# A change to a kernel

A Trainium2 kernel in raw Bass. Each change is traced through the code before it is run; then its result is given, and at the end why.

## The inputs

From the reference program:

~~~python
kernel_name = 'mk_rec_standalone_d1_rec_r8_511c1a'
~~~

The reference program's inputs, by name, type and shape:

~~~text
r_x_dense: float32 [512, 13]
r_x_sparse: int32 [512, 26]
L0_rec_emb_tables: float32 [26, 6250, 64]
L0_rec_w1: float32 [2002, 2002]
L0_rec_b1: float32 [2002]
L0_rec_w2: float32 [2002, 1]
L0_rec_b2: float32 [1]
~~~

## The kernel

This version passes the check below.

~~~python
from contextlib import ExitStack
import concourse.bass as bass
from concourse import mybir
ALU = mybir.AluOpType
ACT = mybir.ActivationFunctionType
AX = mybir.AxisListType
F32 = mybir.dt.float32
F32R = mybir.dt.float32r
I32 = mybir.dt.int32
U32 = mybir.dt.uint32
P = 128
BATCH, DENSE, FIELDS, VOCAB, K = 512, 13, 26, 6250, 64
PAIRS = FIELDS * (FIELDS - 1) // 2
HID = DENSE + FIELDS * K + PAIRS
BT = BATCH // P
Q = 32
WIDE = FIELDS // 4
LAST = WIDE
GROUPS_Z = WIDE + 1
ZT = FIELDS // 2
GROUP_TILES = [[2 * g, 2 * g + 1] for g in range(WIDE)] + [[ZT - 1]]
GROUP_GATHERS = [4] * WIDE + [2]
GROUP_ORDER = [LAST] + list(range(WIDE))
ARRIVALS = [(bt, g) for a in (0, 2) for g in GROUP_ORDER for bt in (a, a + 1)]
N_GATHERS = sum(GROUP_GATHERS[g] for _, g in ARRIVALS)
GROUP_OF = {t: g for g in range(GROUPS_Z) for t in GROUP_TILES[g]}
ROWS_G = FIELDS * FIELDS
HALF = FIELDS // 2
BLOCK_A = [9, 9, 7]
INNER = [n * HALF for n in BLOCK_A]
IT = len(BLOCK_A)
NT = ZT + IT
INNER_AT = [0, 0, DENSE]
ONES_AT = DENSE + INNER[-1]
KROWS = [P] * ZT + INNER[:-1] + [ONES_AT + 1]
INNER_TILES = list(range(ZT, NT))
CHUNKS = [[(0, 502), (502, 500)], [(1002, 500), (1502, 500)]]
HALF_AT = [0, 1002]
HALF_W = [1002, 1000]
CHUNK_COLS = [[slice(at - HALF_AT[h], at - HALF_AT[h] + width) for at, width in CHUNKS[h]] for h in (0, 1)]
HW = max(HALF_W)
BANK = 512
RAW = 5
HL = 7
ER = 5
PACE = 128
WARM = 15
GROUPS = P // 4
PER_BANK = 4
ROUNDS = GROUPS // PER_BANK
ORDER_Z = [t for g in GROUP_ORDER for t in GROUP_TILES[g]]
PIECES = ([("A", t, h) for g in GROUP_ORDER for h in (1, 0) for t in GROUP_TILES[g]]
          + [("A", t, h) for h in (0, 1) for t in INNER_TILES]
          + [("B1", t, 1) for t in ORDER_Z + INNER_TILES]
          + [("B2", t, 0) for t in ORDER_Z + INNER_TILES])
PIECE = {key: n for n, key in enumerate(PIECES)}
SLOT = {(0, 0, "all"): 0, (0, 1, "z"): 3, (1, 0, "all"): 1, (1, 1, "all"): 2, (0, 1, "inner"): 3,
        (2, 1, "z"): 0, (3, 1, "all"): 1, (2, 0, "all"): 2, (3, 0, "all"): 3, (2, 1, "inner"): 0}
AUX = {0: 3, 1: 3, 2: 0, 3: 0}
ET_PARTS = [(LAST, LAST + 1), (0, 2), (2, 4), (4, 5), (5, 6)]
GRAM_ROUNDS = [((bt,), rnd) for bt in (0, 1) for rnd in range(ROUNDS)] + [((2, 3), rnd) for rnd in range(ROUNDS)]
def cell_of(bt, t, h):
    if (bt, h) in ((0, 1), (2, 1)):
        return (bt, h, "inner" if t >= ZT else "z")
    return (bt, h, "all")
def is_first(bt, t, h):
    return t == (ZT if cell_of(bt, t, h)[2] == "inner" else ORDER_Z[0])
def is_last(bt, t, h):
    return t == (ORDER_Z[-1] if cell_of(bt, t, h)[2] == "z" else NT - 1)
def product(ph, t, h, bt):
    return ("product", PIECE[ph, t, h], bt)
def mixed(a, b, every=1):
    out, b = [], list(b)
    for n, item in enumerate(a):
        out.append(item)
        if b and n % every == every - 1:
            out.append(b.pop(0))
    return out + b
def make_todo():
    def a_group(g, bt):
        return [product("A", t, h, bt) for h in (1, 0) for t in GROUP_TILES[g]]
    def inner(ph, h, bt):
        return [product(ph, t, h, bt) for t in INNER_TILES]
    def gram(*bts):
        return [("gram", n) for n, r in enumerate(GRAM_ROUNDS) if r[0] == bts]
    todo = []
    for g in GROUP_ORDER[:-1]:
        todo += a_group(g, 0) + a_group(g, 1)
    p, q = a_group(GROUP_ORDER[-1], 0), a_group(GROUP_ORDER[-1], 1)
    g0, g1 = gram(0), gram(1)
    todo += [p[0], p[1], ("park", 0), p[2]] + g0[:2] + [p[3]] + g0[2:4] + q[:1] + g0[4:6] + q[1:2] + g0[6:]
    todo += [("bounce", 0)] + q[2:3] + g1[:2] + q[3:] + g1[2:] + [("bounce", 1)]
    todo += inner("A", 0, 0) + inner("A", 1, 0) + inner("A", 0, 1) + inner("A", 1, 1)
    def b_group(ph, h, g):
        return [product(ph, t, h, bt) for bt in (2, 3) for t in GROUP_TILES[g]]
    for g in GROUP_ORDER[:4]:
        todo += b_group("B1", 1, g)
    todo += b_group("B2", 0, LAST) + b_group("B1", 1, 3) + b_group("B2", 0, 0) + b_group("B1", 1, 4)
    todo += b_group("B2", 0, 1)
    last = b_group("B1", 1, 5)
    todo += last[:2] + [("park", 2)] + last[2:]
    rest = [s for g in (2, 3, 4, 5) for s in b_group("B2", 0, g)]
    todo += mixed(rest[:9], gram(2, 3)) + [("bounce", 2), ("bounce", 3)] + rest[9:]
    todo += inner("B1", 1, 2) + inner("B1", 1, 3)
    todo += inner("B2", 0, 2) + inner("B2", 0, 3)
    return todo
def et_halves(i, by):
    if by == "act":
        return (0, 1) if i == 3 else (0,)
    return () if i == 3 else (1,)
def landing(k):
    return 6.0 + 1.55 * sum(GROUP_GATHERS[g] for _, g in ARRIVALS[:k + 1])
def make_steps():
    todo = make_todo()
    order = []
    for s in todo:
        if s[0] == "product" and s[1] not in order:
            order.append(s[1])
    place = {n: m for m, n in enumerate(order)}
    left = {}
    for s in todo:
        if s[0] == "product":
            left[s[1]] = left.get(s[1], 0) + 1
    steps = []
    act = dve = pe = 0.0
    turned, crossed = 0, 0
    turned_at, x_at = {}, {}
    split = loaded = begun = 0
    freed, w_at = {}, {}
    copies, inners, evacs, drains = [], [], [], []
    evac_at, grams_done = {}, set()
    def emit(*step):
        steps.append(step)
    def load():
        nonlocal loaded
        while loaded < len(order) and (loaded < RAW or loaded - RAW < split):
            emit("load", loaded)
            loaded += 1
    def can_split():
        return split < len(order) and (split < HL or order[split - HL] in freed)
    def do_split():
        nonlocal split, act, dve
        start = max(act, freed.get(order[split - HL], 0.0) if split >= HL else 0.0)
        emit("split", split)
        act = start + 1.06
        dve = max(dve, act) + 1.23
        w_at[split] = dve
        split += 1
        load()
    def do_turn():
        nonlocal turned, dve
        bt, g = ARRIVALS[turned]
        while copies and copies[0][0] == bt - 2:
            do_copy()
        emit("turn", bt, g)
        dve = max(dve, landing(turned)) + 0.46
        turned_at[turned] = dve
        turned += 1
    def do_cross():
        nonlocal crossed, act, dve
        bt, g = ARRIVALS[crossed]
        emit("x", bt, g)
        act = max(act, turned_at[crossed]) + (1.5 if g == LAST else 0.45)
        dve = max(dve, act) + 0.45
        x_at[bt, g] = dve
        for part, (a, b) in enumerate(ET_PARTS):
            if g == b - 1:
                copies.extend((bt, part, i) for i in range(2 if a == LAST else 4))
        crossed += 1
    def copy_ready():
        return copies and (copies[0][0] < 2 or copies[0][0] - 2 in grams_done)
    def late():
        return 0.0 if len(copies) < 5 else 1.0
    def do_copy():
        nonlocal act, dve
        bt, part, i = copies.pop(0)
        emit("et", bt, part, i)
        wide = ET_PARTS[part][1] - ET_PARTS[part][0] > 1
        act += (0.65 if wide else 0.44) * len(et_halves(i, "act"))
        dve += (0.45 if wide else 0.33) * len(et_halves(i, "dve"))
    def do_evac():
        nonlocal act, dve
        n, ready = evacs.pop(0)
        emit("evac", n)
        both = 2 if len(GRAM_ROUNDS[n][0]) == 2 else 1
        act = max(act, ready) + 0.8 * both
        dve = max(dve, ready) + 0.8 * both
        evac_at[n] = max(act, dve)
    def do_inner():
        nonlocal act, dve
        bt, ready = inners.pop(0)
        emit("inner", bt)
        act = max(act, ready) + 0.75
        dve = max(dve, act) + 0.8
        x_at[bt, None] = dve
    def do_drain():
        nonlocal dve
        cell, ready = drains.pop(0)
        emit("drain", cell)
        dve = max(dve, ready) + (1.75 if cell[2] == "all" else 3.2)
    def background(until):
        while True:
            if inners and inners[0][1] <= act + 0.2 and act < until:
                do_inner()
            elif evacs and evacs[0][1] <= max(act, dve) + 0.2 and min(act, dve) < until:
                do_evac()
            elif crossed < turned and act < until:
                do_cross()
            elif drains and drains[0][1] <= dve and dve < until:
                do_drain()
            elif turned < len(ARRIVALS) and landing(turned) <= dve + 0.6 and dve < until:
                do_turn()
            elif can_split() and split <= begun + 3 and freed.get(order[split - HL], 0.0) <= act and act < until:
                do_split()
            elif copy_ready() and act < until + late() and dve < until + 1.5 + 0.5 * late():
                do_copy()
            elif can_split() and freed.get(order[split - HL], 0.0) <= act and max(act, dve) < until:
                do_split()
            else:
                return
    load()
    for s in todo:
        background(pe)
        if s[0] == "product":
            ph, t, h = PIECES[s[1]]
            bt = s[2]
            m = place[s[1]]
            begun = max(begun, m)
            if is_first(bt, t, h):
                while any(SLOT[c[0]] == SLOT[cell_of(bt, t, h)] for c in drains):
                    do_drain()
            if t < ZT:
                k = ARRIVALS.index((bt, GROUP_OF[t]))
                while turned <= k:
                    do_turn()
                while crossed <= k:
                    do_cross()
                key = (bt, GROUP_OF[t])
            else:
                while (bt, None) not in x_at:
                    do_inner()
                key = (bt, None)
            while split <= m:
                do_split()
            pe = max(pe, x_at[key] + 0.1, w_at[m] + 0.1) + 1.37
            emit(*s)
            left[s[1]] -= 1
            if left[s[1]] == 0:
                freed[s[1]] = pe
            if is_last(bt, t, h) and cell_of(bt, t, h)[2] != "z":
                drains.append((cell_of(bt, t, h), pe - 0.7))
        elif s[0] == "gram":
            bts, rnd = GRAM_ROUNDS[s[1]]
            if rnd == 0:
                while any(c[0] in bts for c in copies):
                    do_copy()
            while evacs and evacs[0][0] <= s[1] - (2 if len(bts) == 1 else 1):
                do_evac()
            back = s[1] - (2 if len(bts) == 1 else 1)
            pe = max(pe, evac_at.get(back, 0.0) + 0.1, max(act, dve) if rnd == 0 else 0.0) + 0.9 * len(bts)
            emit(*s)
            evacs.append((s[1], pe + 0.1))
            if rnd == ROUNDS - 1:
                grams_done.update(bts)
        elif s[0] == "bounce":
            while evacs:
                do_evac()
            emit(*s)
            inners.append((s[1], max(act, dve) + (6.2 if s[1] < 3 else 9.0)))
        elif s[0] == "park":
            while drains:
                do_drain()
            emit(*s)
            act = max(act, pe) + 0.65
            dve = max(dve, pe) + 0.75
    while drains:
        do_drain()
    return steps, order
STEPS, USED = make_steps()
RANK = {n: m for m, n in enumerate(USED)}
PRODUCTS = [s[1:] for s in STEPS if s[0] == "product"]
XS = [s for s in STEPS if s[0] in ("x", "inner")]
ETS = [s[1:] for s in STEPS if s[0] == "et"]
RELEASE = {}
ENDS = {}
for _n, _bt in PRODUCTS:
    _ph, _t, _h = PIECES[_n]
    if is_last(_bt, _t, _h):
        ENDS[_n, _bt] = cell_of(_bt, _t, _h)
for _n in USED:
    RELEASE[max(k for k, p in enumerate(PRODUCTS) if p[0] == _n)] = _n
RELEASED = [RELEASE[k] for k in sorted(RELEASE)]
CELL_ENDS = [k for k, p in enumerate(PRODUCTS) if p in ENDS]
ENDED = [ENDS[PRODUCTS[k]] for k in CELL_ENDS]
OWN_ENDS = [k for k in CELL_ENDS if k not in RELEASE]
DRAINS = [s[1] for s in STEPS if s[0] == "drain"]
PARKED = [(0, 1, "z"), (2, 1, "z")]
def released_count(n):
    return RELEASED.index(n) + 1
def split_count(bt, t):
    return XS.index(("x", bt, GROUP_OF[t]) if t < ZT else ("inner", bt)) + 1
def turned_count(bt, g):
    return ARRIVALS.index((bt, g)) + 1
def last_round(bt):
    return max(n for n, (bts, rnd) in enumerate(GRAM_ROUNDS) if bt in bts) + 1
def et_count(bt, by):
    return max(k for k, e in enumerate([e for e in ETS if et_halves(e[2], by)]) if e[0] == bt) + 1
def build(nc, dense_t, idx, base, emb, w1, w2, b2, out, gram_dram):
    with ExitStack() as ctx:
        def sb(name, shape, dt):
            return ctx.enter_context(nc.sbuf_tensor(name, shape, dt))
        def sem(name):
            return ctx.enter_context(nc.semaphore(name))
        x_idx = sb("x_idx", [P, N_GATHERS], I32)
        field_base = sb("field_base", [P, N_GATHERS], I32)
        wrap = sb("wrap", [P, N_GATHERS], F32)
        row_idx = sb("row_idx", [P, N_GATHERS], U32)
        ones = sb("ones", [P, P], F32)
        pace = sb("pace", [P, PACE], F32)
        warm = sb("warm", [P, 1], F32)
        E = sb("E", [P, ER, 4, K], F32)
        T = sb("T", [P, 2, WIDE, 2, P], F32)
        T6 = sb("T6", [P, 2, 2, 2, Q], F32)
        X24 = sb("X24", [P, 2, P], F32)
        ET = sb("ET", [P, GROUPS, 4, Q], F32)
        G = sb("G", [P, FIELDS, P], F32)
        x_in = sb("x_in", [P, BT, IT, P], F32)
        x_hi = sb("x_hi", [P, NT, BATCH], F32R)
        x_lo = sb("x_lo", [P, NT, BATCH], F32R)
        w_raw = sb("w_raw", [P, RAW, HW], F32)
        w_hi = sb("w_hi", [P, HL, HW], F32R)
        w_lo = sb("w_lo", [P, HL, HW], F32R)
        parked = sb("parked", [P, HALF_W[1]], F32)
        w2_all = sb("w2_all", [P, HID], F32)
        b2_all = sb("b2_all", [P, 1], F32)
        parts = sb("parts", [P, BT, 4], F32)
        logit = sb("logit", [P, BT], F32)
        result = sb("result", [P, BT], F32)
        slot = [ctx.enter_context(nc.psum_tensor(f"slot{n}", [P, 2 * BANK], F32)) for n in range(4)]
        idx_landed = sem("idx_landed")
        base_landed = sem("base_landed")
        idx_step = sem("idx_step")
        idx_ready = sem("idx_ready")
        consts_landed = sem("consts_landed")
        dense_landed = sem("dense_landed")
        ones_ready = sem("ones_ready")
        paced = sem("paced")
        table_ready = sem("table_ready")
        et_pad_ready = sem("et_pad_ready")
        ones_row_ready = sem("ones_row_ready")
        e_landed = [sem(f"e_landed{n}") for n in range(ER)]
        w_landed = [sem(f"w_landed{n}") for n in range(RAW)]
        turned = sem("turned")
        x24_ready = sem("x24_ready")
        et_by_act = sem("et_by_act")
        et_by_dve = sem("et_by_dve")
        x_hi_ready = sem("x_hi_ready")
        x_split = sem("x_split")
        w_hi_ready = sem("w_hi_ready")
        w_split = sem("w_split")
        piece_done = sem("piece_done")
        half_done = sem("half_done")
        cell_done = sem("cell_done")
        parked_act = sem("parked_act")
        parked_dve = sem("parked_dve")
        summed = sem("summed")
        drained = sem("drained")
        gram_done = sem("gram_done")
        g_copied_act = sem("g_copied_act")
        g_copied_dve = sem("g_copied_dve")
        g_stored = sem("g_stored")
        x_in_landed = [sem(f"x_in_landed{bt}") for bt in range(BT)]
        logit_ready = sem("logit_ready")
        result_ready = sem("result_ready")
        out_stored = sem("out_stored")
        emb_rows = emb.rearrange("f v k -> (f v) k")
        def w_source(m):
            ph, t, h = PIECES[USED[m]]
            return w_raw[0:KROWS[t], m % RAW, 0:HALF_W[h]]
        def w_parts(m):
            ph, t, h = PIECES[USED[m]]
            return (w_hi[0:KROWS[t], m % HL, 0:HALF_W[h]], w_lo[0:KROWS[t], m % HL, 0:HALF_W[h]])
        def x_group(bt, g):
            b = slice(bt * P, (bt + 1) * P)
            if g == LAST:
                return X24[:, bt % 2, :], x_hi[:, ZT - 1, b], x_lo[:, ZT - 1, b]
            return T[:, bt % 2, g], x_hi[:, 2 * g:2 * g + 2, b], x_lo[:, 2 * g:2 * g + 2, b]
        INNER_PARTS = [(KROWS[ZT], slice(0, IT - 1)), (KROWS[NT - 1], slice(IT - 1, IT))]
        def x_inner_parts(bt, rows, tiles):
            b = slice(bt * P, (bt + 1) * P)
            return [x[0:rows, ZT + tiles.start:ZT + tiles.stop, b] for x in (x_hi, x_lo)]
        def et_copy(bt, part, i, h):
            r = bt % 2
            a, b = ET_PARTS[part]
            to = ET[64 * r + Q * h:64 * r + Q * h + Q]
            if a == LAST:
                src = X24[64 * h + Q * i:64 * h + Q * i + Q, r, :].rearrange("k (j s) -> k j s", j=4)
                return to[:, :, :, 4 * WIDE + i].rearrange("k s j -> k j s"), src
            if b == a + 1:
                src = T[Q * i:Q * i + Q, r, a, h, :].rearrange("k (j s) -> k j s", j=4)
                return to[:, :, :, 4 * a + i].rearrange("k s j -> k j s"), src
            src = T[Q * i:Q * i + Q, r, a:b, h, :].rearrange("k g (j s) -> k g j s", j=4)
            at = to[:, :, :, 4 * a:4 * b].rearrange("k s j (g i) -> k g j s i", i=4)
            return at[:, :, :, :, i], src
        def gram_view(bt, s, bank):
            v = slot[AUX[bt]][Q * s:Q * s + FIELDS, bank * BANK:bank * BANK + PER_BANK * 4 * FIELDS]
            return v.rearrange("i (g s j) -> i g s j", g=PER_BANK, s=4)[:, :, s, :]
        def gram_place(r, s, rnd):
            v = G[Q * r:Q * r + FIELDS, :, Q * s + PER_BANK * rnd:Q * s + PER_BANK * (rnd + 1)]
            return v.rearrange("i j g -> i g j")
        def gram_banks(n):
            bts, rnd = GRAM_ROUNDS[n]
            return [(bt, rnd % 2 if len(bts) == 1 else b) for b, bt in enumerate(bts)]
        def cell_end(k):
            if k in RELEASE:
                return piece_done, released_count(RELEASE[k])
            return cell_done, OWN_ENDS.index(k) + 1
        block = ctx.enter_context(nc.Block())
        @block.sync
        def _(sp):
            sp.dma_start(x_idx[:], idx).then_inc(idx_landed, 16)
            for step in STEPS:
                if step[0] == "load":
                    m = step[1]
                    ph, t, h = PIECES[USED[m]]
                    if m == 3:
                        sp.wait_ge(e_landed[0], 16 * GROUP_GATHERS[ARRIVALS[0][1]])
                    if m >= RAW:
                        sp.wait_ge(w_split, m - RAW + 1)
                    sp.dma_start(w_source(m), w1[t, 0:KROWS[t], HALF_AT[h]:HALF_AT[h] + HALF_W[h]])\
                      .then_inc(w_landed[m % RAW], 16)
                if step == ("load", HL + RAW):
                    sp.dma_start(w2_all[:], w2.rearrange("n o -> (o n)").partition_broadcast(P))\
                      .then_inc(consts_landed, 16)
                    sp.dma_start(b2_all[:], b2.partition_broadcast(P)).then_inc(consts_landed, 16)
                if step[0] == "bounce":
                    bt = step[1]
                    r = bt % 2
                    sp.wait_ge(g_copied_act, last_round(bt))
                    sp.wait_ge(g_copied_dve, last_round(bt))
                    sp.dma_start(gram_dram[bt].rearrange("(i j) b -> i j b", i=FIELDS), G[Q * r:Q * r + FIELDS])\
                      .then_inc(g_stored, 16)
                    sp.wait_ge(g_stored, 16 * (bt + 1))
                    if bt == 0:
                        sp.wait_ge(ones_row_ready, 1)
                    a0 = 0
                    for m, n in enumerate(BLOCK_A):
                        flat = gram_dram[bt, (FIELDS + 1) * a0:(FIELDS + 1) * (a0 + n), :]
                        sp.dma_start(x_in[INNER_AT[m]:INNER_AT[m] + INNER[m], bt, m, :],
                                     flat.rearrange("(a d) b -> a d b", a=n)[:, 1:1 + HALF, :])\
                          .then_inc(x_in_landed[bt], 16)
                        a0 += n
            sp.wait_ge(result_ready, 1)
            sp.dma_start(out.rearrange("(p t) o -> p (t o)", t=BT), result[:]).then_inc(out_stored, 16)
            sp.wait_ge(out_stored, 16)
        @block.gpsimd
        def _(pool):
            nc.gpsimd.memset(ones[:], 1.0).then_inc(ones_ready, 1)
            nc.gpsimd.memset(ET[:, :, :, FIELDS:Q], 0.0).then_inc(et_pad_ready, 1)
            pool.wait_ge(idx_ready, 1)
            at = 0
            for k, (bt, g) in enumerate(ARRIVALS):
                if k >= ER:
                    pool.wait_ge(turned, k - ER + 1)
                for j in range(GROUP_GATHERS[g]):
                    nc.gpsimd.indirect_dma_start(
                        out=E[:, k % ER, j, :], out_offset=None, in_=emb_rows,
                        in_offset=bass.IndirectOffsetOnAxis(ap=row_idx[:, at:at + 1], axis=0))\
                      .then_inc(e_landed[k % ER], 16)
                    at += 1
                    nc.gpsimd.memset(pace[:], 0.0).then_inc(paced, 1)
                    pool.wait_ge(paced, at)
        @block.scalar
        def _(act):
            act.dma_start(field_base[:], base).then_inc(base_landed, 16)
            act.dma_start(x_in[0:DENSE, :, IT - 1, :], dense_t).then_inc(dense_landed, 16)
            act.wait_ge(ones_ready, 1)
            nc.scalar.activation(warm[:], ones[:, 0:1], ACT.Sigmoid).then_inc(table_ready, 1)
            for step in STEPS:
                if step[0] == "split":
                    m = step[1]
                    act.wait_ge(w_landed[m % RAW], 16 * (m // RAW + 1))
                    if m >= HL:
                        act.wait_ge(piece_done, released_count(USED[m - HL]))
                    nc.scalar.copy(w_parts(m)[0], w_source(m)).then_inc(w_hi_ready, 1)
                if step[0] == "x":
                    bt, g = step[1:]
                    act.wait_ge(turned, turned_count(bt, g))
                    src, hi, lo = x_group(bt, g)
                    if g == LAST:
                        for a in range(2):
                            for h in range(2):
                                to = X24[64 * h:64 * h + 64, bt % 2, :].rearrange("k (j a s) -> k j a s", j=2, a=2)
                                last = nc.scalar.copy(to[:, :, a, :], T6[64 * a:64 * a + 64, bt % 2, :, h, :])
                        last.then_inc(x24_ready, 1)
                        act.wait_ge(x24_ready, bt + 1)
                    nc.scalar.copy(hi, src).then_inc(x_hi_ready, 1)
                if step[0] == "et":
                    bt, part, i = step[1:]
                    if bt >= 2:
                        act.wait_ge(gram_done, last_round(bt - 2))
                    for h in et_halves(i, "act"):
                        to, src = et_copy(bt, part, i, h)
                        last = nc.scalar.copy(to, src)
                    last.then_inc(et_by_act, 1)
                if step[0] == "park":
                    act.wait_ge(half_done, ENDED.index((step[1], 1, "z")) + 1)
                    if step[1] == 2:
                        act.wait_ge(drained, 2 * (DRAINS.index((0, 1, "inner")) + 1))
                    nc.scalar.copy(parked[:, 0:500], slot[SLOT[step[1], 1, "z"]][:, 0:500]).then_inc(parked_act, 1)
                if step[0] == "evac":
                    act.wait_ge(gram_done, step[1] + 1)
                    rnd = GRAM_ROUNDS[step[1]][1]
                    for bt, b in gram_banks(step[1]):
                        if bt >= 2:
                            act.wait_ge(g_stored, 16 * (bt - 1))
                        for s in (0, 1):
                            last = nc.scalar.copy(gram_place(bt % 2, s, rnd), gram_view(bt, s, b))
                    last.then_inc(g_copied_act, 1)
                if step[0] == "inner":
                    bt = step[1]
                    act.wait_ge(x_in_landed[bt], 16 * IT)
                    if bt == 0:
                        act.wait_ge(dense_landed, 16)
                        act.wait_ge(ones_row_ready, 1)
                    for rows, tiles in INNER_PARTS:
                        last = nc.scalar.copy(x_inner_parts(bt, rows, tiles)[0], x_in[0:rows, bt, tiles, :])
                    last.then_inc(x_hi_ready, 1)
            act.wait_ge(logit_ready, 1)
            act.wait_ge(consts_landed, 32)
            nc.scalar.activation(result[:], logit[:], ACT.Sigmoid, bias=b2_all[:, 0:1]).then_inc(result_ready, 1)
        @block.vector
        def _(dve):
            dve.wait_ge(idx_landed, 16)
            nc.vector.tensor_scalar(wrap[:], x_idx[:], 0.0, float(VOCAB), ALU.is_lt, ALU.mult).then_inc(idx_step, 1)
            dve.wait_ge(idx_step, 1)
            nc.vector.scalar_tensor_tensor(out=wrap[:], in0=x_idx[:], scalar=float(VOCAB - 1), in1=wrap[:],
                                           op0=ALU.min, op1=ALU.add).then_inc(idx_step, 1)
            dve.wait_ge(idx_step, 2)
            dve.wait_ge(base_landed, 16)
            nc.vector.scalar_tensor_tensor(out=row_idx[:], in0=wrap[:], scalar=0.0, in1=field_base[:],
                                           op0=ALU.max, op1=ALU.add).then_inc(idx_ready, 1)
            nc.vector.memset(x_in[96:ONES_AT + 1, :, IT - 1, :], 1.0).then_inc(ones_row_ready, 1)
            landed = [0] * ER
            for step in STEPS:
                if step[0] == "split":
                    m = step[1]
                    dve.wait_ge(w_hi_ready, m + 1)
                    hi, lo = w_parts(m)
                    nc.vector.tensor_tensor(lo, w_source(m), hi.bitcast(F32), ALU.subtract).then_inc(w_split, 1)
                if step[0] == "turn":
                    bt, g = step[1:]
                    k = ARRIVALS.index((bt, g))
                    landed[k % ER] += 16 * GROUP_GATHERS[g]
                    dve.wait_ge(e_landed[k % ER], landed[k % ER])
                    if bt >= 2:
                        dve.wait_ge(et_by_act, et_count(bt - 2, "act"))
                    if g == LAST:
                        src = E[:, k % ER, 0:2, :].rearrange("p j (h c) -> p j h c", h=2)
                        nc.vector.transpose(T6[:, bt % 2], src).then_inc(turned, 1)
                    else:
                        src = E[:, k % ER].rearrange("p j (h c) -> p j h c", h=2)
                        to = T[:, bt % 2, g].rearrange("p h (j s) -> p j h s", j=4)
                        nc.vector.transpose(to, src).then_inc(turned, 1)
                if step[0] == "x":
                    bt, g = step[1:]
                    dve.wait_ge(x_hi_ready, XS.index(step) + 1)
                    src, hi, lo = x_group(bt, g)
                    nc.vector.tensor_tensor(lo, src, hi.bitcast(F32), ALU.subtract).then_inc(x_split, 1)
                if step[0] == "et" and et_halves(step[3], "dve"):
                    bt, part, i = step[1:]
                    if bt >= 2:
                        dve.wait_ge(gram_done, last_round(bt - 2))
                    to, src = et_copy(bt, part, i, 1)
                    nc.vector.tensor_copy(to, src).then_inc(et_by_dve, 1)
                if step[0] == "park":
                    sem_end, count = cell_end(CELL_ENDS[ENDED.index((step[1], 1, "z"))])
                    dve.wait_ge(sem_end, count)
                    nc.vector.tensor_copy(parked[:, 500:1000], slot[SLOT[step[1], 1, "z"]][:, BANK:BANK + 500])\
                      .then_inc(parked_dve, 1)
                if step[0] == "evac":
                    dve.wait_ge(gram_done, step[1] + 1)
                    rnd = GRAM_ROUNDS[step[1]][1]
                    for bt, b in gram_banks(step[1]):
                        if bt >= 2:
                            dve.wait_ge(g_stored, 16 * (bt - 1))
                        for s in (2, 3):
                            last = nc.vector.tensor_copy(gram_place(bt % 2, s, rnd), gram_view(bt, s, b))
                    last.then_inc(g_copied_dve, 1)
                if step[0] == "inner":
                    bt = step[1]
                    dve.wait_ge(x_hi_ready, XS.index(step) + 1)
                    for rows, tiles in INNER_PARTS:
                        hi, lo = x_inner_parts(bt, rows, tiles)
                        last = nc.vector.tensor_tensor(lo, x_in[0:rows, bt, tiles, :], hi.bitcast(F32), ALU.subtract)
                    last.then_inc(x_split, 1)
                if step[0] == "drain":
                    cell = step[1]
                    bt, h, part = cell
                    c = ENDED.index(cell)
                    if cell == DRAINS[0]:
                        dve.wait_ge(consts_landed, 32)
                    for q, (at, width) in enumerate(CHUNKS[h]):
                        if q == 0:
                            dve.wait_ge(half_done, c + 1)
                        else:
                            sem_end, count = cell_end(CELL_ENDS[c])
                            dve.wait_ge(sem_end, count)
                        acc = slot[SLOT[cell]][:, q * BANK:q * BANK + width]
                        if part == "inner":
                            n = PARKED.index((bt, h, "z"))
                            dve.wait_ge(parked_act, n + 1)
                            nc.vector.tensor_tensor(acc, acc, parked[:, q * 500:q * 500 + 500], ALU.add)\
                              .then_inc(summed, 1)
                            dve.wait_ge(summed, 2 * n + q + 1)
                        nc.vector.scalar_tensor_tensor(
                            out=acc, in0=acc, scalar=0.0, in1=w2_all[:, at:at + width], op0=ALU.max,
                            op1=ALU.mult, accum_out=parts[:, bt, 2 * h + q:2 * h + q + 1]).then_inc(drained, 1)
            dve.wait_ge(drained, 2 * len(DRAINS))
            nc.vector.tensor_reduce(logit[:], parts[:], AX.X, ALU.add).then_inc(logit_ready, 1)
        @block.tensor
        def _(pe):
            pe.wait_ge(ones_ready, 1)
            for n in range(WARM):
                nc.tensor.matmul(slot[0][:, 0:P], ones[:], ones[:], start=True, stop=True)
            used = {}
            k = 0
            for step in STEPS:
                if step[0] == "gram":
                    n = step[1]
                    bts, rnd = GRAM_ROUNDS[n]
                    if n == 0:
                        pe.wait_ge(parked_act, 1)
                        pe.wait_ge(parked_dve, 1)
                        pe.wait_ge(et_pad_ready, 1)
                    elif (bts, rnd) == ((2, 3), 0):
                        pe.wait_ge(parked_act, 2)
                        pe.wait_ge(parked_dve, 2)
                    back = 2 if len(bts) == 1 else 1
                    if n >= back:
                        pe.wait_ge(g_copied_act, n - back + 1)
                        pe.wait_ge(g_copied_dve, n - back + 1)
                    if rnd == 0:
                        pe.wait_ge(et_by_act, max(et_count(bt, "act") for bt in bts))
                        pe.wait_ge(et_by_dve, max(et_count(bt, "dve") for bt in bts))
                    for q in range(PER_BANK):
                        for bt, b in gram_banks(n):
                            r = bt % 2
                            e = ET[64 * r:64 * r + 64, PER_BANK * rnd + q]
                            at = BANK * b + q * 4 * FIELDS
                            last = nc.tensor.matmul(slot[AUX[bt]][:, at:at + 4 * FIELDS], e.rearrange("k s f -> k (s f)"),
                                                    e[:, :, 0:FIELDS], start=True, stop=True)
                    last.then_inc(gram_done, 1)
                if step[0] == "product":
                    n, bt = step[1:]
                    ph, t, h = PIECES[n]
                    cell = cell_of(bt, t, h)
                    s = SLOT[cell]
                    pe.wait_ge(w_split, RANK[n] + 1)
                    pe.wait_ge(x_split, split_count(bt, t))
                    first, end = is_first(bt, t, h), is_last(bt, t, h)
                    if first:
                        if cell[2] == "inner":
                            pe.wait_ge(g_copied_act, last_round(1 if bt == 0 else 3))
                            pe.wait_ge(g_copied_dve, last_round(1 if bt == 0 else 3))
                        elif s in used and used[s] in PARKED:
                            pe.wait_ge(parked_act, PARKED.index(used[s]) + 1)
                            pe.wait_ge(parked_dve, PARKED.index(used[s]) + 1)
                        elif s in used:
                            pe.wait_ge(drained, 2 * (DRAINS.index(used[s]) + 1))
                        used[s] = cell
                    hi, lo = w_parts(RANK[n])
                    xh = x_hi[0:KROWS[t], t, bt * P:(bt + 1) * P]
                    xl = x_lo[0:KROWS[t], t, bt * P:(bt + 1) * P]
                    for q, cols in enumerate(CHUNK_COLS[h]):
                        for m, (x, w) in enumerate(((xh, hi), (xh, lo), (xl, hi))):
                            last = nc.tensor.matmul(slot[s][:, q * BANK:q * BANK + CHUNKS[h][q][1]], x, w[:, cols],
                                                    start=(first and m == 0), stop=(end and m == 2))
                        if q == 0 and end:
                            last.then_inc(half_done, 1)
                    if k in RELEASE:
                        last.then_inc(piece_done, 1)
                    elif end:
                        last.then_inc(cell_done, 1)
                    k += 1
def kernel(r_x_dense, r_x_sparse, L0_rec_emb_tables, L0_rec_w1, L0_rec_b1, L0_rec_w2, L0_rec_b2):
    import numpy as np
    import concourse.bacc as bacc
    from concourse.bass_utils import run_bass_kernel_spmd
    cols, base = [], []
    for bt, g in ARRIVALS:
        for j in range(GROUP_GATHERS[g]):
            rows, fields = [], []
            for i in range(4):
                if g == LAST:
                    rows.append(4 * (Q * (2 * j + i // 2) + np.arange(Q)) + bt)
                    fields.append(np.full(Q, 4 * WIDE + i % 2))
                else:
                    rows.append(4 * (Q * j + np.arange(Q)) + bt)
                    fields.append(np.full(Q, 4 * g + i))
            rows, fields = np.concatenate(rows), np.concatenate(fields)
            cols.append(r_x_sparse[rows, fields])
            base.append(fields * VOCAB)
    idx = np.ascontiguousarray(np.stack(cols, axis=1))
    base = np.ascontiguousarray(np.stack(base, axis=1).astype(np.int32))
    dense_t = np.ascontiguousarray(r_x_dense.reshape(P, BT, DENSE).transpose(2, 1, 0))
    triu = {}
    for i in range(FIELDS):
        for j in range(i + 1, FIELDS):
            triu[i, j] = DENSE + FIELDS * K + len(triu)
    w_rows = np.zeros((NT, P), np.int64)
    for g in range(WIDE):
        for h in range(2):
            for i in range(4):
                w_rows[2 * g + h, Q * i:Q * i + Q] = DENSE + (4 * g + i) * K + Q * h + np.arange(Q)
    for h in range(2):
        for i in range(2):
            at = 64 * h + Q * i
            w_rows[ZT - 1, at:at + Q] = DENSE + (4 * WIDE + i) * K + Q * h + np.arange(Q)
    w_rows[NT - 1, 0:DENSE] = np.arange(DENSE)
    a0 = 0
    for m, n in enumerate(BLOCK_A):
        for a in range(n):
            for d in range(HALF):
                i, j = divmod((FIELDS + 1) * (a0 + a) + d + 1, FIELDS)
                w_rows[ZT + m, INNER_AT[m] + a * HALF + d] = triu[min(i, j), max(i, j)]
        a0 += n
    w_rows[NT - 1, ONES_AT] = HID
    w_tiles = np.ascontiguousarray(np.concatenate([L0_rec_w1, L0_rec_b1[None, :]], axis=0)[w_rows])
    arrays = {
        "dense_t": dense_t, "idx": idx, "base": base, "emb": np.ascontiguousarray(L0_rec_emb_tables),
        "w1": w_tiles, "w2": np.ascontiguousarray(L0_rec_w2), "b2": np.ascontiguousarray(L0_rec_b2),
    }
    nc = bacc.Bacc("TRN2", target_bir_lowering=False, num_devices=1)
    args = [nc.dram_tensor(name, a.shape, mybir.dt.from_np(a.dtype), kind="ExternalInput").ap()
            for name, a in arrays.items()]
    out = nc.dram_tensor("out", (BATCH, 1), F32, kind="ExternalOutput").ap()
    gram_dram = nc.dram_tensor("gram_dram", (BT, ROWS_G, P), F32, kind="Internal").ap()
    build(nc, *args, out, gram_dram)
    return run_bass_kernel_spmd(nc, [arrays], core_ids=[0]).results[0]["out"]
~~~

## The check

Each version is built for the chip and then run in the instruction-level simulator with its race detector on. The run must end, and the outputs must be finite and agree with the reference within bounds. A version can fail by a data race, a semaphore race, a deadlock, NaN or inf, wrong values, a read of memory that it has not written, or a refusal by the build. The simulator fills memory that was never written with NaN and refuses most reads of bytes that still belong to an earlier tile.

## Change 1, to the kernel above

~~~diff
--- before.py
+++ after.py
@@ -44,7 +44,9 @@
 HL = 7
 ER = 5
 PACE = 128
-WARM = 15
+WARM = 28
+EARLY = 3
+SOON = 4
 GROUPS = P // 4
 PER_BANK = 4
 ROUNDS = GROUPS // PER_BANK
@@ -160,7 +162,7 @@
         nonlocal crossed, act, dve
         bt, g = ARRIVALS[crossed]
         emit("x", bt, g)
-        act = max(act, turned_at[crossed]) + (1.5 if g == LAST else 0.45)
+        act = max(act, turned_at[crossed]) + (0.95 if g == LAST else 0.45)
         dve = max(dve, act) + 0.45
         x_at[bt, g] = dve
         for part, (a, b) in enumerate(ET_PARTS):
@@ -219,6 +221,9 @@
             else:
                 return
     load()
+    for _ in range(EARLY):
+        do_split()
+    act = dve = 0.0
     for s in todo:
         background(pe)
         if s[0] == "product":
@@ -351,7 +356,8 @@
         e_landed = [sem(f"e_landed{n}") for n in range(ER)]
         w_landed = [sem(f"w_landed{n}") for n in range(RAW)]
         turned = sem("turned")
-        x24_ready = sem("x24_ready")
+        x24_by_act = sem("x24_by_act")
+        x24_by_dve = sem("x24_by_dve")
         et_by_act = sem("et_by_act")
         et_by_dve = sem("et_by_dve")
         x_hi_ready = sem("x_hi_ready")
@@ -389,6 +395,9 @@
         def x_inner_parts(bt, rows, tiles):
             b = slice(bt * P, (bt + 1) * P)
             return [x[0:rows, ZT + tiles.start:ZT + tiles.stop, b] for x in (x_hi, x_lo)]
+        def x24_copy(bt, a, h):
+            to = X24[64 * h:64 * h + 64, bt % 2, :].rearrange("k (j a s) -> k j a s", j=2, a=2)
+            return to[:, :, a, :], T6[64 * a:64 * a + 64, bt % 2, :, h, :]
         def et_copy(bt, part, i, h):
             r = bt % 2
             a, b = ET_PARTS[part]
@@ -468,8 +477,11 @@
                         in_offset=bass.IndirectOffsetOnAxis(ap=row_idx[:, at:at + 1], axis=0))\
                       .then_inc(e_landed[k % ER], 16)
                     at += 1
-                    nc.gpsimd.memset(pace[:], 0.0).then_inc(paced, 1)
-                    pool.wait_ge(paced, at)
+                    if at == SOON:
+                        pool.wait_ge(idx_ready, 2)
+                    if at > SOON:
+                        nc.gpsimd.memset(pace[:], 0.0).then_inc(paced, 1)
+                        pool.wait_ge(paced, at - SOON)
         @block.scalar
         def _(act):
             act.dma_start(field_base[:], base).then_inc(base_landed, 16)
@@ -489,11 +501,10 @@
                     src, hi, lo = x_group(bt, g)
                     if g == LAST:
                         for a in range(2):
-                            for h in range(2):
-                                to = X24[64 * h:64 * h + 64, bt % 2, :].rearrange("k (j a s) -> k j a s", j=2, a=2)
-                                last = nc.scalar.copy(to[:, :, a, :], T6[64 * a:64 * a + 64, bt % 2, :, h, :])
-                        last.then_inc(x24_ready, 1)
-                        act.wait_ge(x24_ready, bt + 1)
+                            last = nc.scalar.copy(*x24_copy(bt, a, 0))
+                        last.then_inc(x24_by_act, 1)
+                        act.wait_ge(x24_by_act, bt + 1)
+                        act.wait_ge(x24_by_dve, bt + 1)
                     nc.scalar.copy(hi, src).then_inc(x_hi_ready, 1)
                 if step[0] == "et":
                     bt, part, i = step[1:]
@@ -532,14 +543,17 @@
         @block.vector
         def _(dve):
             dve.wait_ge(idx_landed, 16)
-            nc.vector.tensor_scalar(wrap[:], x_idx[:], 0.0, float(VOCAB), ALU.is_lt, ALU.mult).then_inc(idx_step, 1)
-            dve.wait_ge(idx_step, 1)
-            nc.vector.scalar_tensor_tensor(out=wrap[:], in0=x_idx[:], scalar=float(VOCAB - 1), in1=wrap[:],
-                                           op0=ALU.min, op1=ALU.add).then_inc(idx_step, 1)
-            dve.wait_ge(idx_step, 2)
-            dve.wait_ge(base_landed, 16)
-            nc.vector.scalar_tensor_tensor(out=row_idx[:], in0=wrap[:], scalar=0.0, in1=field_base[:],
-                                           op0=ALU.max, op1=ALU.add).then_inc(idx_ready, 1)
+            for n, c in enumerate((slice(0, SOON), slice(SOON, N_GATHERS))):
+                nc.vector.tensor_scalar(wrap[:, c], x_idx[:, c], 0.0, float(VOCAB), ALU.is_lt, ALU.mult)\
+                  .then_inc(idx_step, 1)
+                dve.wait_ge(idx_step, 2 * n + 1)
+                nc.vector.scalar_tensor_tensor(out=wrap[:, c], in0=x_idx[:, c], scalar=float(VOCAB - 1), in1=wrap[:, c],
+                                               op0=ALU.min, op1=ALU.add).then_inc(idx_step, 1)
+                dve.wait_ge(idx_step, 2 * n + 2)
+                if n == 0:
+                    dve.wait_ge(base_landed, 16)
+                nc.vector.scalar_tensor_tensor(out=row_idx[:, c], in0=wrap[:, c], scalar=0.0, in1=field_base[:, c],
+                                               op0=ALU.max, op1=ALU.add).then_inc(idx_ready, 1)
             nc.vector.memset(x_in[96:ONES_AT + 1, :, IT - 1, :], 1.0).then_inc(ones_row_ready, 1)
             landed = [0] * ER
             for step in STEPS:
@@ -564,6 +578,11 @@
                         nc.vector.transpose(to, src).then_inc(turned, 1)
                 if step[0] == "x":
                     bt, g = step[1:]
+                    if g == LAST:
+                        dve.wait_ge(turned, turned_count(bt, g))
+                        for a in range(2):
+                            last = nc.vector.tensor_copy(*x24_copy(bt, a, 1))
+                        last.then_inc(x24_by_dve, 1)
                     dve.wait_ge(x_hi_ready, XS.index(step) + 1)
                     src, hi, lo = x_group(bt, g)
                     nc.vector.tensor_tensor(lo, src, hi.bitcast(F32), ALU.subtract).then_inc(x_split, 1)
~~~

### Trace

**Step 1. The hunks.**
1. `WARM` 15 to 28; new `EARLY = 3`, `SOON = 4`. Touches `slot[0][:, 0:P]`.
2. `do_cross` cost 1.5 to 0.95 for `LAST`: can alter the order in `STEPS`.
3. Three `do_split()` calls before the todo loop, then `act = dve = 0.0`.
4. `x24_ready` replaced by `x24_by_act` and `x24_by_dve`.
5. New helper `x24_copy(bt, a, h)` over `X24` and `T6`.
6. Pool: the first four gathers are unpaced; a second wait on `idx_ready`; `paced` counts shift by four.
7. Scalar `x` step: only h=0 copies, then two waits.
8. Vector prologue: index arithmetic in two column ranges; `idx_step` reaches 4, `idx_ready` 2.
9. Vector `x` step: the h=1 copies of `X24`.

**Step 2. Warm matmuls.** Each still writes `slot[0][:, 0:P]` from `ones`, with `start=True`, after `pe.wait_ge(ones_ready, 1)`. The first real user of slot 0 is a later PE product with `start=first`, and the PSUM page states that PE writes land in issue order. No other engine reads slot 0 before that. The larger count costs only time.

**Step 3. Early splits: can the loads supply them?** `load()` emits loads 0 to 4, then each `do_split` emits a split and one more load: split 0, load 5, split 1, load 6, split 2, load 7. On SP, loads 0, 1 and 2 have no wait; load 3 waits `e_landed[0]` for 16*2 = 32. Splits 0 to 2 use `w_landed[0..2]` at 16 and need nothing from load 3. If `EARLY` were 4, split 3 would wait for load 3, hence for gathers; even that closes, because gathers need only `idx_ready`, which DVE raises before its step loop. Load 5 waits `w_split >= 1`, given by split 0. No cycle.

`split >= HL` is false for 0 to 2, so `order[split - HL]` affects nothing. `w_hi_ready` is raised by ACT and compared with m+1 by DVE, in split order on both engines. Names: `EARLY` is defined at module level before `make_steps()` runs.

**Step 4. Could reordered `STEPS` break a wait?** All engines walk one list, so a wait met by earlier list entries cannot form a cycle. The time model chooses order, but guards remain: products force turn, cross and split; `gram` round 0 forces its copies; `park` forces drains; `bounce` forces evacs. The forced `while split <= m` relies on piece m-7 being finished by the product order in `make_todo`, which is untouched.

One guard is time-dependent: a turn for bt=2 pops only copies already appended. If turn 12 preceded cross 10, DVE would wait for bt=0 copies listed later. By the model, `landing(10)` is 6+1.55*42 = 71.1, `landing(11)` is 77.3 and `landing(12)` is 80.4; background takes a ready cross before a turn while `act < until`. Some 9 µs separate the two, and the cost change shortens ACT's model time. The products of (0,5) also force that cross. The order is not worked out entry by entry, but nothing here moves toward the hazard.

**Step 5. Index arithmetic.** n=0: columns 0:4, waits `idx_step` 1 and 2, then `base_landed`, then `idx_ready` becomes 1. n=1: columns 4:88, waits 3 and 4, then `idx_ready` becomes 2. Each dependent DVE pair has its semaphore wait, which the Trainium skill's VectorE page requires for same-engine read-after-write. `base_landed` was already awaited on this engine before n=1. Operands and dtypes are the former ones, sliced.

**Step 6. Gathers.** k=0 is (0, LAST): columns 0 and 1; k=1 is (1, LAST): columns 2 and 3. All lie in `row_idx[:, 0:4]`, covered by `idx_ready >= 1`. After the fourth, `at == 4` triggers `wait_ge(idx_ready, 2)`, before column 4 is read. Does DVE writing columns 4:88 collide with these gathers? The columns are disjoint bytes.

At `at = 5` the memset brings `paced` to 1 and the wait is for 5-4 = 1; at 88 it is 84 for 84. Two gathers share `e_landed[0]`, but every wait asks for the full 32, which needs both. Slot 0's next gather, k=5, waits `turned >= 1`, after DVE has waited for those 32. The four unpaced gathers write different parts of `E`. The Trainium skill does not give a limit that four 128-row gathers would clearly exceed.

**Step 7. The split X24 copy: shapes.** `X24[64h:64h+64, r, :]` viewed as j=2, a=2, s=32 gives [64, 2, 32] at fixed a; the source `T6[64a:64a+64, r, :, h, :]` is also [64, 2, 32]. For h=1, DVE writes partitions 64 to 127 from starts 0 and 64: one SBUF input, legal starts, so the two-input quadrant hazard is absent. Between them the engines cover h=0,1 by a=0,1, all of `X24[:, r]`.

**Step 8. Read-after-write on X24.** ACT: `turned` wait, two h=0 copies, `x24_by_act`, then waits both counters at bt+1, then hi. `LAST` arrivals run bt 0, 1, 2, 3, so both counters equal bt+1 then. DVE: `wait_ge(turned, turned_count)` orders its own transpose before its T6 read; copies; `x24_by_dve`; then waits `x_hi_ready`, which ACT raises only after `x24_by_dve`. Its lo read thus follows both halves. The a=0 copy carries no increment, but the skill calls ScalarE and VectorE queues strict FIFO, so the last copy's count covers it.

Deadlock? DVE's increment needs only `turned`, set by its own earlier instruction, and ACT has no prior debt in this step. The pair closes.

**Step 9. Reuse of X24 and T6 at bt=2.** DVE writes h=1 of r=0. Earlier readers: ACT's hi for bt=0, awaited through `x_hi_ready`; DVE's lo and its h=1 et copies, which precede turn (2, LAST), whose `turned` count DVE has awaited. ACT's et copies for `LAST` take `et_halves(0/1, "act")` = (0,), hence only partitions 0 to 63.

ACT writes h=0: DVE waits `et_by_act` for ACT's own et reads before the turn that ACT awaits, and DVE's lo(0) precedes that turn. `T6[:, 0]` is rewritten by turn (2, LAST); ACT's T6 reads finished before `x_hi_ready` for (0, LAST), DVE's own before that too. bt=3 mirrors bt=1.

**Step 10. Et copies.** ACT reads h=0, which it wrote and awaited; DVE reads h=1, awaited through the loop via ACT. No `x24_ready` user remains, and one extra semaphore is negligible.

**Step 11. Weighing.** No fault was met. The riskiest new access is DVE's write of `X24[64:128]` against ACT's hi read; `act.wait_ge(x24_by_dve, bt + 1)` closes the forward direction and `dve.wait_ge(x_hi_ready, XS.index(step) + 1)` the reuse. Residual doubt lies in the regenerated order of `STEPS` and the unpaced gathers. The forecast is a pass.

Verdict before the run: it passes the check (chance of passing: 88 in 100).

### Result

The version passed the check.

## Why change 1 passed

A near version failed with a data race:

~~~text
RaceCondition: Single-core race (core 0)
READ(T6) without proper synchronization with prior op WRITE(T6) which is DVE instruction #11, but this READ is only synchronized with DVE instructions through #5.
Prior Instruction I-1287 : DVE StreamTranspose wait:S[e_landed0]>=32 out=[dt.float32@T6_set:[[256, 128], [1, 128]]] in=[dt.float32@E_set:[[1280, 128], [1, 128]]]  update:S[turned]++1
Current Instruction I-1288 : DVE TensorCopy out=[dt.float32@X24_set+16384:[[256, 64], [64, 2], [1, 32]]] in=[dt.float32@T6_set+32:[[256, 64], [64, 2], [1, 32]]] 
~~~

From that version to this one:

~~~diff
--- before.py
+++ after.py
@@ -580,4 +580,5 @@
                     bt, g = step[1:]
                     if g == LAST:
+                        dve.wait_ge(turned, turned_count(bt, g))
                         for a in range(2):
                             last = nc.vector.tensor_copy(*x24_copy(bt, a, 1))
~~~

The easiest place to break was the new DVE read of `T6`. The transpose writing `T6[:, bt % 2]` and the h=1 copies reading it now share one engine, so no ACT wait stands between them. The closing line is `dve.wait_ge(turned, turned_count(bt, g))`. For (0, `LAST`) it waits for 1, the increment that the transpose itself carries.

The near version differs by that line alone. Its message names the pair: I-1287, the StreamTranspose into `T6` that updates `turned`, and I-1288, a TensorCopy from `T6_set+32` to `X24_set+16384`. With 256 elements per partition in each buffer, these offsets are h=1 and partition 64: `x24_copy(0, 0, 1)`. The read was synchronized only through DVE #5; the write was #11.

The message applies a rule that the Trainium skill's VectorE page states: queue order and the DRAIN do not make a same-engine read-after-write safe. Before the change, ACT did all four `T6` copies behind `act.wait_ge(turned, turned_count(bt, g))`.

Another new edge, ACT's hi copy reading the half that DVE wrote, is closed by `act.wait_ge(x24_by_dve, bt + 1)`. Neither version was run on a chip.

The trace in hindsight. The forecast was right. Step 8 decided it by closing the transpose-to-copy read on DVE; step 11 ranked the `X24` handoff riskier.

Step 4 is false: "`landing(10)` is 6+1.55*42 = 71.1" should be 6+1.55*40 = 68, and "`landing(11)` is 77.3" should be 74.2. "turn 12 preceded cross 10" uses wrong indices: bt=2 first arrives at 14, landing 89.7, and (0,5) is arrival 12, landing 80.4.

Step 5 is false in "columns 4:88": `N_GATHERS` is 4*26 = 104, so the range is 4:104. Step 6 is false in "DVE writing columns 4:88"; "at 88 it is 84 for 84" holds but is not the end, which is 100 for 100 at 104.

The result settles the step order and the unpaced gathers for the simulator only.

To carry over. When copies move onto the engine that also produces their source, check for a wait that covers that producer, or an explicit drain, before the first read, since program order on VectorE does not make a read-after-write safe.
